# A change to a kernel

A Trainium2 kernel in raw Bass. Each change is traced through the code before it is run; then its result is given, and at the end why.

## The inputs

From the reference program:

~~~python
kernel_name = 'mk_hybrid_d1_jaxref_r4_f2c84c'
~~~

The reference program's inputs, by name, type and shape:

~~~text
L0_attn_a_X: float32 [4, 2048, 256]
L0_attn_a_q_proj: float32 [256, 256]
L0_attn_a_k_proj: float32 [256, 256]
L0_attn_a_v_proj: float32 [256, 256]
L0_attn_a_o_proj: float32 [256, 256]
L0_attn_b_W_k: float32 [256, 256]
L0_attn_b_W_v: float32 [256, 256]
L0_attn_b_W_c: float32 [256, 256]
L0_attn_b_leaky_key_beta: float32 [1, 16, 1, 1]
L0_attn_b_key_scale: float32 [1, 16, 1, 1]
L0_attn_b_v_coef: float32 [1, 16, 1, 1]
L0_attn_b_val_scale: float32 [1, 16, 1, 1]
L0_ffn_W_r: float32 [256, 256]
L0_ffn_W_k: float32 [256, 256]
L0_ffn_W_v: float32 [256, 256]
L0_ffn_mu_r: float32 [256]
L0_ffn_mu_k: float32 [256]
~~~

## The kernel

This version passes the check below. Parts that the changes do not touch are left out, as marked.

~~~python
from contextlib import ExitStack
import concourse.bass as bass
from concourse import mybir
F32 = mybir.dt.float32
BF16 = mybir.dt.bfloat16
I32 = mybir.dt.int32
ACT = mybir.ActivationFunctionType
ALU = mybir.AluOpType
AX_X = mybir.AxisListType.X
P = 128
B, S, D, H = 4, 2048, 256, 16
DK = D // H
KT = D // P
NT = S // P
CH = 512
NCH = S // CH
TB = CH // P
HG = 4
NHG = H // HG
VW = DK + 1
BL = CH // 32
EPS = 1e-5
NORM_EPS = 1e-10
SCALE = {"A": DK ** -0.5, "B": 1.0}
# ... lines 25 to 33 left out
for _runs, _part in ((K_RUNS, K_PART), (Q_RUNS, Q_PART)):
    assert all(_part[_r:_r + _n] == tuple(range(_p, _p + _n)) for _r, _p, _n in _runs)
# ... lines 36 to 39 left out
ATT = (("A", 0), ("A", 1), ("B", 0), ("B", 1), ("A", 2), ("A", 3), ("B", 2), ("B", 3))
NI = len(ATT) * NHG
def head_group():
    groups, sets = [], []
    for qc in range(NCH):
        d = TB * qc
        for kb in range(d + 1):
            g = len(groups)
            for half in range(2):
                groups.append([[(qc, kb, 2 * half + n, 0, CH, 0)] for n in range(2)])
            sets.append((g + 1, qc, kb, [(g + j // 2, j % 2, j, 0, CH, 0) for j in range(HG)], 2))
        g = len(groups)
        for half in range(2):
            groups.append([[(qc, d + 1, 2 * half + n, P, 3 * P, 0), (qc, d + 3, 2 * half + n, 3 * P, P, 3 * P)]
                           for n in range(2)])
        sets.append((g + 1, qc, d + 1, [(g + j // 2, j % 2, j, P, 3 * P, 0) for j in range(HG)], 0))
        sets.append((g + 1, qc, d + 3, [(g + j // 2, j % 2, j, 3 * P, P, 3 * P) for j in range(HG)], 2))
        g = len(groups)
        groups.append([[(qc, d + 2, 2 * n, 2 * P, 2 * P, 0), (qc, d + 2, 2 * n + 1, 2 * P, 2 * P, 2 * P)]
                       for n in range(2)])
        sets.append((g, qc, d + 2, [(g, j // 2, j, 2 * P, 2 * P, 2 * P * (j % 2)) for j in range(HG)], 1))
    return groups, sets
GROUPS, SETS = head_group()
NG = len(GROUPS)
NTOT = NI * NG
NS_BUF = 3
NP_BUF = 6
AHEAD = NS_BUF
HINT_AHEAD = 12
FRONT = -AHEAD - 1
FIRST_OF = [min(i for i, g in enumerate(GROUPS) if g[0][0][0] == qc) for qc in range(NCH)]
LAST_OF = [max(i for i, g in enumerate(GROUPS) if g[0][0][0] == qc) for qc in range(NCH)]
DIAG_OF = [min(i for i, g in enumerate(GROUPS) if g[0][0][0] == qc and g[0][0][1] == TB * qc) for qc in range(NCH)]
DIAG = [i for i, g in enumerate(GROUPS) if g[0][0][1] >= TB * g[0][0][0]]
KEY_LAST = [max(i for i, g in enumerate(GROUPS) if any(u[1] // TB == c for bk in g for u in bk)) for c in range(NCH)]
MAX_GB = 2
MAX_BUF = NS_BUF
MAX_PIECES = []
for _qb in range(NT):
    _n = _qb // TB + 1
    MAX_PIECES.append((_qb, 0, min(_n, MAX_GB)))
    if _n > MAX_GB:
        MAX_PIECES.append((_qb, MAX_GB, _n - MAX_GB))
NMP = len(MAX_PIECES)
MAX_HALF = sum(1 for _qb, _, _ in MAX_PIECES if _qb < NT // 2)
MAX_TURN = next(_i for _i in range(MAX_HALF + 1, NMP) if _i % MAX_BUF == 0 and MAX_PIECES[_i][2] < MAX_GB)
class Job:
    def __init__(self, kind, b, c, att, t0, off=None):
        self.kind, self.b, self.c, self.att, self.t0 = kind, b, c, att, t0
        self.off = off or OFFSETS[kind]
# ... lines 90 to 96 stand in the diff
T_M = {"load": -10, "o0": 0, "o1": 2, "ln": 3, "t0": 12, "t1": 14, "diff": 13, "shift": 16, "k0": 18, "k1": 20, "r0": 26,
       "r1": 28, "f0": 30, "f1": 32, "out": 34}
T_B = {"lnb": 32, "bt0": 40, "bt1": 46, "bk0": 48, "bk1": 50, "bv0": 52, "bv1": 54, "w": 55, "u": 57, "vt0": 59, "vt1": 61,
# ... lines 100 to 105 stand in the diff
OFFSETS = {"P": T_P, "MA": {**T_M, **T_B}, "MB": T_M}
def job_list():
    def start(k, c):
        return (k * NHG + c) * NG
    jobs = [Job("P", 0, c, 0, -90 + 14 * c, T_P0) for c in range(NCH)]
    for c in range(NCH):
        jobs.append(Job("P", 1, c, 1, start(0, c) + 2, {**T_P1, "load": -59} if c == 0 else T_P1))
    for k, b in ((1, 0), (2, 1), (5, 2), (6, 3)):
        jobs += [Job("MA", b, c, k + 1, start(k, c) + FRONT) for c in range(NCH)]
    for k, b in ((3, 0), (4, 1)):
        for c in range(NCH):
            jobs.append(Job("MB", b, c, k, start(k, c) + FRONT))
# ... lines 118 to 124 stand in the diff
FIRST_SLOT = -110
W_FIRST = (WQ, WK, WV)
W_LATER = (FR, FK, FV, BK, BV, WO, BC)
LAST_SLOT = NTOT + 140
def seg_at(slot):
    if slot < 1:
        return -1
    slot = min(slot, NTOT - 1)
    n, i = divmod(slot, NG)
    done = [qc for qc in range(NCH) if i > FIRST_OF[qc]]
    return n * NCH + len(done) - 1
class Part:
    def __init__(self, n, bank, before, seg):
        self.n, self.bank, self.before, self.seg = n, bank, before, seg
SIDE_BANKS = (4, 5, 6, 7)
def number_parts():
    order = sorted((j.t0 + j.off[name], i, seq, name)
                   for i, j in enumerate(JOBS) for seq, name in enumerate(PE_PARTS[j.kind])
                   if name != "flag" or j.c == NCH - 1)
    filled = {bk: 0 for bk in SIDE_BANKS}
    slots = []
    for n, (slot, i, _, name) in enumerate(order):
        seg = seg_at(slot)
        if slot < 0:
            bank = SIDE_BANKS[n % len(SIDE_BANKS)]
        elif slot >= NTOT:
            bank = 6 + n % 2
        else:
            bank = 7 - seg % 2
        JOBS[i].at[name] = Part(n, bank, filled[bank], seg + 1 if slot >= NTOT else seg)
        filled[bank] += 1
        slots.append((slot, bank))
    return slots
PART_SLOTS = number_parts()
def parts_before(bank, slot):
    return sum(1 for s, bk in PART_SLOTS if bk == bank and s < slot)
def number(kinds, what, of=lambda j: 1):
    n = 0
    for j in JOBS:
        if j.kind in kinds:
            j.at[what] = n
            n += of(j)
    return n
number(("P", "MA", "MB"), "job")
number(("MA", "MB"), "ffn")
number(("MA",), "ma")
number(("P",), "p")
number(("P", "MA"), "chan")
number(("P", "MA"), "unit", lambda j: 4 if j.kind == "P" else 2)
UNIT_STORES = [3 + 3 * (j.kind == "MA" and j.c == 0) for j in JOBS if j.kind != "MB"
               for _ in range(4 if j.kind == "P" else 2)]
NPARTS = 4
LN_ORDER = sorted((j.t0 + off, i, name) for i, j in enumerate(JOBS)
                  for name, off in j.off.items() if name in ("ln", "lnb"))
# ... lines 179 to 184 stand in the diff
    parts = [[next(j, None), j] for j in jobs]
    for slot in range(FIRST_SLOT, LAST_SLOT):
        main(slot)
        for p in parts:
            while p[0] is not None and p[0] <= slot:
                p[0] = next(p[1], None)
    assert all(p[0] is None for p in parts)
def hybrid_kernel(nc, t, out):
    with ExitStack() as ctx:
        def sb(name, shape, dt=F32):
            return ctx.enter_context(nc.sbuf_tensor(name, shape, dt))
        def sem(name):
            return ctx.enter_context(nc.semaphore(name))
        part_a = nc.dram_tensor("part_a", (2, 2, 3 * DK, H, S), BF16, kind="Internal").ap()
        part_b = nc.dram_tensor("part_b", (2, 3 * DK, H, S + 1), BF16, kind="Internal").ap()
        rows_d = nc.dram_tensor("max_rows", (3, HG * CH), BF16, kind="Internal").ap()
        o_d = nc.dram_tensor("o_chan", (2, KT, P, S), F32, kind="Internal").ap()
        x2_d = nc.dram_tensor("x_mid", (B, S, D), F32, kind="Internal").ap()
        wT = sb("wT", [P, 10, KT, D])
        k_st = sb("k_st", [P, HG, S], BF16)
        q_st = sb("q_st", [P, HG, S], BF16)
        v_st = sb("v_st", [P, 2, NT, H, VW])
        probs = sb("probs", [P, NP_BUF, 2 * CH])
        o_norm = sb("o_norm", [P, NCH, BL, 32])
        o_blk = sb("o_blk", [P, 2, CH])
        o_out = sb("o_out", [P, 2, CH])
        o_in = sb("o_in", [P, KT, CH])
        x_buf = sb("x_buf", [P, 2, TB, D])
# ... lines 213 to 244 left out
        n_max = sb("n_max", [P, NCH])
# ... lines 246 to 249 left out
        flags = {"A": sb("flags_a", [1, 2, H + 2 * NHG], I32), "B": sb("flags_b", [1, 1, H + 2 * NHG], I32)}
# ... lines 251 to 276 left out
        s_x = [sem(f"x_loaded{i}") for i in range(2)]
        s_x_out = [sem(f"x_stored{i}") for i in range(2)]
        s_ln = sem("norm_ready")
        s_part = sem("part_in_psum")
# ... lines 281 to 289 left out
        s_o_in = sem("o_chunk_loaded")
# ... lines 291 to 305 left out
        s_k = [sem(f"keys_loaded{c}") for c in range(NCH)]
        s_q = [sem(f"queries_loaded{c}") for c in range(NCH)]
# ... lines 308 to 312 left out
        s_ot = sem("o_channel_major")
# ... lines 314 to 318 left out
        def turned_bank(n, half):
            return 2 * ((n * NG + AHEAD - 1) % NS_BUF) + 1 if half else 1
        def flags_of(k):
            a, b = ATT[k]
            return flags[a][:, b % 2 if a == "A" else 0, :]
        def first_of_instance(slot):
            n, i = divmod(slot + AHEAD, NG)
            return n if i == 0 and 0 <= n < NI else None
        @block.sync
        def _(sp):
# ... lines 329 to 331 left out
            def load_weight(i):
                w = t["weights"][i]
                if i in (WO, BC):
                    for kt in range(KT):
                        for two in range(2):
                            src = w.rearrange("(m p) (k g j e) -> p m k g j e", p=P, k=KT, g=2, j=HG)[:, :, kt, two]
                            dst = w_nat[:, i].rearrange("p m (k j g e) -> p m k j g e", k=KT, j=HG, g=2)[:, :, kt, :, two]
                            for m in range(KT):
                                sp.dma_start(dst[:, m], src[:, m]).then_inc(s_w[i], 16)
                else:
                    sp.dma_start(w_nat[:, i], w.rearrange("(m p) d -> p m d", p=P)).then_inc(s_w[i], 16)
            def load_x(j):
                n = j.at["job"]
                if n >= 2:
                    left = JOBS[n - 2]
                    if left.kind == "P":
                        sp.wait_ge(s_ln, left.at["ln"] + 1)
                    else:
                        sp.wait_ge(s_x_out[n % 2], 16 * x_stores(n - 2))
                if j.kind == "MB":
                    sp.wait_ge(s_x_out[JOB["MA", j.b, j.c].at["job"] % 2], 16 * x_stores(JOB["MA", j.b, j.c].at["job"]))
                src = x2_v if j.kind == "MB" else x_d
                sp.dma_start(x_buf[:, n % 2], src[j.b, j.c]).then_inc(s_x[n % 2], 16)
            def x_stores(n):
                return sum(1 for j in JOBS[n % 2:n + 1:2] if j.kind != "P")
            def p_job(j):
                if j.b or j.c >= 2:
                    yield j.t0 + j.off["load"]
                    load_x(j)
                for i in range(4):
                    yield j.t0 + j.off[f"u{i}"] + j.off["store"]
                    u = j.at["unit"] + i
                    sp.wait_ge(s_low, u + 1)
                    for r in range(3):
                        sp.dma_start(part_a[j.b % 2, i % 2, r * DK:(r + 1) * DK, (i // 2) * 8:(i // 2 + 1) * 8,
                                            j.c * CH:(j.c + 1) * CH].rearrange("e h n -> h e n"),
                                     parts[:, u % NPARTS, r, :]).then_inc(s_store[u % NPARTS], 16)
# ... lines 369 to 374 stand in the diff
                sp.wait_ge(s_x2, 2 * (j.at["ffn"] + 1))
                dst = x2_v if j.kind == "MA" else out_d
                sp.dma_start(dst[j.b, j.c], x_buf[:, n % 2]).then_inc(s_x_out[n % 2], 16)
                if j.kind == "MB":
                    return
                for m in range(KT):
                    yield j.t0 + j.off["store"] + 2 * m
                    u = j.at["unit"] + m
                    sp.wait_ge(s_low, u + 1)
                    for r in range(3):
                        rows = part_b[j.b % 2, r * DK:(r + 1) * DK, m * 8:(m + 1) * 8, :].rearrange("e h n -> h e n")
                        sp.dma_start(rows[:, :, 1 + j.c * CH:1 + (j.c + 1) * CH],
                                     parts[:, u % NPARTS, r, :]).then_inc(s_store[u % NPARTS], 16)
                        if j.c == 0:
                            sp.dma_start(rows[:, :, 0:1], parts[:, u % NPARTS, r, 0:1],
                                         allow_slow_non_contiguous=True).then_inc(s_store[u % NPARTS], 16)
            def load_o(j):
                f = j.at["ffn"]
                if f >= 1:
# ... lines 394 to 399 stand in the diff
                n, qc = divmod(sg, NCH)
                k, hg = divmod(n, NHG)
                i = (k * KT + hg // 2) * NCH + qc
                sp.wait_ge(s_ot, i + 1)
                if k >= 2:
                    last = [j for j in FFN if ATT.index(("A" if j.kind == "MA" else "B", j.b)) == k - 2][-1]
                    sp.wait_ge(s_o_in, 32 * (last.at["ffn"] + 1))
                sp.dma_start(o_d[k % 2, hg // 2, :, qc * CH:(qc + 1) * CH], o_out[:, i % 2, :]).then_inc(s_o_out[i % 2], 16)
            def chunk_stored(k, c):
                a, b = ATT[k]
                j = JOB["P" if a == "A" else "MA", b, c]
                for u in range(j.at["unit"], j.at["unit"] + (4 if a == "A" else 2)):
                    sp.wait_ge(s_store[u % NPARTS], stored(u))
            def load_keys(n, c):
                k, hg = divmod(n, NHG)
                a, b = ATT[k]
                if n >= 1:
                    sp.wait_ge(s_scores, (n - 1) * NG + KEY_LAST[c] + 1)
                if hg == 0:
                    chunk_stored(k, c)
                src = part_a[b % 2, 1] if a == "A" else part_b[b % 2]
                for r, part, rows in K_RUNS:
                    sp.dma_start(k_st[r * DK:(r + rows) * DK, :, c * CH:(c + 1) * CH],
                                 src[part * DK:(part + rows) * DK, hg * HG:(hg + 1) * HG,
                                     c * CH:(c + 1) * CH]).then_inc(s_k[c], 16)
            def load_queries(n, c):
                k, hg = divmod(n, NHG)
                a, b = ATT[k]
                if n >= 1:
                    sp.wait_ge(s_scores, (n - 1) * NG + LAST_OF[c] + 1)
# ... lines 430 to 432 left out
                at = c * CH + (a == "B")
# ... lines 434 to 439 left out
            def place_maxima(n):
                k, hg = divmod(n, NHG)
                if hg == 0 and ATT[k][0] == "A":
                    sp.wait_ge(s_fl, ATT[k][1] + 1)
                if n == ATT.index(("B", 0)) * NHG:
                    sp.wait_ge(s_setup, 1)
                grp = sp.value_load(flags_of(k)[:, H + hg:H + hg + 1])
                with sp.If(grp > 0):
                    for c in range(NCH):
                        sp.wait_ge(s_q[c], 16 * (len(Q_RUNS) + 1) * (n + 1))
                    for j in range(HG):
                        flag = sp.value_load(flags_of(k)[:, hg * HG + j:hg * HG + j + 1])
                        with sp.If(flag > 0):
                            for half in range(2):
                                sp.wait_ge(s_mx["row"], 2 * (n * HG + j) + half + 1)
                                rows = q_st[MROW:KROWS, j, half * (S // 2):(half + 1) * (S // 2)]
                                for r in range(3):
                                    sp.dma_start(rows[r:r + 1].rearrange("o (t q) -> o t q", t=NT // 2),
                                                 m_part[half][r][:, :]).then_inc(s_mx[f"placed{half}"], 16)
                        with sp.Else():
                            sp.sem_inc(s_mx["placed0"], 48)
                            sp.sem_inc(s_mx["placed1"], 48)
                with sp.Else():
                    sp.sem_inc(s_mx["placed0"], 48 * HG)
                    sp.sem_inc(s_mx["placed1"], 48 * HG)
            FFN = [j for j in JOBS if j.kind != "P"]
            loads = {}
            for n in range(NI):
                k, hg = divmod(n, NHG)
                for c in range(NCH):
                    free = [(n - 1) * NG + g[c] - AHEAD + 1 if n else FIRST_SLOT for g in (LAST_OF, KEY_LAST)]
                    j = JOB["P" if ATT[k][0] == "A" else "MA", ATT[k][1], c]
                    there = FIRST_SLOT if hg else j.t0 + (j.off["u3"] + j.off["store"] if j.kind == "P" else j.off["store"] + 2) + 2
                    loads.setdefault(max(free[0], there), []).append((load_queries, n, c))
                    loads.setdefault(max(free[1], there), []).append((load_keys, n, c))
            def main(slot):
                for load, n, c in loads.get(slot, ()):
                    load(n, c)
                n = first_of_instance(slot)
# ... lines 479 to 488 stand in the diff
                         allow_slow_non_contiguous=True).then_inc(s_par, 16)
            sp.dma_start(mu[:, 1, :], t["mu_k"].rearrange("(k p) -> p k", p=P),
                         allow_slow_non_contiguous=True).then_inc(s_par, 16)
            col = "a h b c -> h (a b c)"
            row = "a h b c -> (a b c) h"
            sp.dma_start(head_col[:, 0:1], t["beta"].rearrange(col)).then_inc(s_par, 16)
            sp.dma_start(head_col[:, 1:2], t["v_coef"].rearrange(col)).then_inc(s_par, 16)
            sp.dma_start(head_col[:, 2:3], t["key_scale"].rearrange(col)).then_inc(s_par, 16)
            sp.dma_start(head_row[:, :], t["val_scale"].rearrange(row)).then_inc(s_par, 16)
            load_weight(WO)
            load_weight(BC)
            sp.wait_ge(s_rows_set, 1)
            sp.dma_start(rows_d, q_st[0:3, 0, :]).then_inc(s_rows, 16)
            sp.wait_ge(s_rows, 16)
            interleaved([p_job(j) if j.kind == "P" else m_job(j) for j in JOBS], main)
            for i in range(2):
                sp.wait_ge(s_x_out[i], 16 * sum(1 for j in JOBS[i::2] if j.kind != "P"))
        @block.gpsimd
        def _(pool):
            steps = [0]
            def step(ins):
                steps[0] += 1
                ins.then_inc(s_pool, 1)
            def settle():
                pool.wait_ge(s_pool, steps[0])
            step(pool.memset(ident[:, :], 0.0))
            settle()
            step(pool.affine_select(out=ident[:, :], in_=ident[:, :], compare_op=ALU.not_equal, fill=1.0, base=0,
# ... lines 517 to 558 left out
            def p_job(j):
                if j.c == 0:
                    yield j.t0 + j.off["u0"]
                    if j.att >= 2:
                        pool.wait_ge(s_pv, (j.att - 1) * NHG * NG)
                    pool.memset(v_st[0:1, j.att % 2, 0, :, DK:VW], 1.0).then_inc(s_one, 1)
                for i in range(4):
                    yield j.t0 + j.off[f"u{i}"] + 2
                    low_part(j.at["unit"] + i)
            def m_job(j):
                f = j.at["ffn"]
                yield j.t0 + j.off["diff"]
                earlier = [i for i in JOBS if i.t0 < j.t0]
                if f >= 1:
                    pool.wait_ge(s_part, [i for i in earlier if i.kind != "P"][-1].at["r1"].n + 1)
                if any(i.kind == "P" for i in earlier):
                    pool.wait_ge(s_part, [i for i in earlier if i.kind == "P"][-1].at["n"].n + 1)
# ... lines 576 to 579 left out
                for m in range(KT):
                    yield j.t0 + j.off["k1"] + 1 + 2 * m
                    pool.wait_ge(*emptied(j.at[f"k{m}"]))
                    pool.tensor_tensor(buf_u[:, m, :], buf_u[:, m, :], buf_u[:, m, :], ALU.mult).then_inc(s_kact, 1)
                if j.kind == "MB":
                    return
                n = j.at["ma"]
                for m in range(KT):
                    yield j.t0 + j.off["bk1"] + 1 + 2 * m
                    pool.wait_ge(s_kblk, 2 * n + m + 1)
                    pool.wait_ge(s_part, j.at["r1"].n + 1)
                    pool.tensor_tensor(buf_a[:, m, :], k_blk[:, m, :], k_blk[:, m, :], ALU.mult).then_inc(s_ksq, 1)
                for m in range(KT):
                    yield j.t0 + j.off["w"] + m
# ... lines 594 to 596 left out
                for i in range(2):
                    yield j.t0 + j.off[f"vt{i}"] + 1
# ... lines 599 to 601 left out
                yield j.t0 + j.off["vb"]
                pool.wait_ge(s_vfac, n + 1)
                dst = v_st[:, j.att % 2, TB * j.c:TB * (j.c + 1), :, 0:DK]
                src = buf_v[:, :, :].rearrange("p t (h e) -> p t h e", e=DK)
                fac = v_fac[:, :].rearrange("p (t h) -> p t h", t=TB).unsqueeze(3).to_broadcast([P, TB, H, DK])
                last = pool.tensor_tensor(dst, src, fac, ALU.mult)
# ... lines 608 to 612 left out
                for m in range(KT):
                    yield j.t0 + j.off["low"] + 2 * m
                    low_part(j.at["unit"] + m)
            def mask(g):
                n, i = divmod(g, NG)
# ... lines 618 to 622 left out
                elif kb == 1:
# ... lines 624 to 630 left out
            def main(slot):
                g = slot + 2
                if 0 <= g < NTOT and g % NG in DIAG:
                    mask(g)
            interleaved([p_job(j) if j.kind == "P" else m_job(j) for j in JOBS], main)
        @block.scalar
        def _(act):
# ... lines 638 to 644 left out
            def setup():
                yield JOBS[1].t0
# ... lines 647 to 655 left out
            def p_job(j):
                if j.b == 0:
                    for kt in range(KT):
                        yield j.t0 + j.off[f"t{kt}"]
                        part = j.at[f"t{kt}"]
                        act.wait_ge(s_part, part.n + 1)
                        nc.scalar.copy(xT[:, j.at["chan"] % 2, kt, :], ps[:, part.bank, :]).then_inc(s_side[part.bank], 1)
                for i in range(4):
                    yield j.t0 + j.off[f"u{i}"]
                    u, part = j.at["unit"] + i, j.at[f"u{i}"]
                    act.wait_ge(s_part, part.n + 1)
# ... lines 667 to 669 left out
                for i in range(2):
                    yield j.t0 + j.off[f"v{i}"]
                    part = j.at[f"v{i}"]
                    act.wait_ge(s_part, part.n + 1)
                    dst = v_st[:, j.att % 2, TB * j.c + 2 * i:TB * j.c + 2 * i + 2, :, 0:DK]
                    src = ps[:, part.bank, :].rearrange("p (t h e) -> p t h e", t=2, e=DK)
                    nc.scalar.copy(dst, src).then_inc(s_side[part.bank], 1)
            def m_job(j):
                for m in range(KT):
                    yield j.t0 + j.off[f"k{m}"]
                    part = j.at[f"k{m}"]
                    act.wait_ge(s_part, part.n + 1)
                    nc.scalar.activation(buf_u[:, m, :], ps[:, part.bank, :], ACT.Relu).then_inc(s_side[part.bank], 1)
                for i in range(2):
                    yield j.t0 + j.off[f"r{i}"]
                    part = j.at[f"r{i}"]
                    act.wait_ge(s_part, part.n + 1)
                    earlier = [o for o in JOBS if o.t0 < j.t0 and o.kind == "MA"]
# ... lines 688 to 693 left out
                if j.kind == "MB":
                    return
                for m in range(KT):
                    yield j.t0 + j.off[f"bv{m}"]
                    part = j.at[f"bv{m}"]
                    act.wait_ge(s_part, part.n + 1)
# ... lines 700 to 702 left out
                for i in range(2):
                    yield j.t0 + j.off[f"vt{i}"]
                    part = j.at[f"vt{i}"]
                    act.wait_ge(s_part, part.n + 1)
                    nc.scalar.copy(buf_v[:, 2 * i:2 * i + 2, :].rearrange("p t d -> p (t d)"),
                                   ps[:, part.bank, :]).then_inc(s_side[part.bank], 1)
            def main(slot):
# ... lines 710 to 716 left out
                nc.scalar.activation(probs[:, g % NP_BUF, :], ps[:, bk:bk + 2, :].rearrange("p a n -> p (a n)"), ACT.Exp,
                                     scale=SCALE[ATT[g // (NHG * NG)][0]]).then_inc(s_probs, 1)
            interleaved([setup()] + [p_job(j) if j.kind == "P" else m_job(j) for j in JOBS], main)
        @block.tensor
        def _(pe):
# ... lines 722 to 745 left out
            def setup(slot):
                if slot == JOBS[1].t0:
                    for n, i in enumerate(W_LATER):
                        weight(len(W_FIRST) + n, i)
                if slot == JOBS[3].t0:
# ... lines 751 to 760 left out
            def turn(part, src, kt):
# ... lines 762 to 764 left out
                last.then_inc(s_part, 1)
            def project_channels(part, w, m, src):
# ... lines 767 to 770 left out
                last.then_inc(s_part, 1)
            def project_tokens(part, w, half, src):
# ... lines 773 to 778 left out
                last.then_inc(s_part, 1)
            def p_job(j, at):
                src = xT[:, j.at["chan"] % 2]
                for kt in range(KT):
                    if at == j.off[f"t{kt}"]:
                        pe.wait_ge(s_ln, j.at["ln"] + 1)
                        turn(j.at[f"t{kt}"], xn, kt)
                for i in range(4):
                    if at == j.off[f"u{i}"]:
                        for kt in range(KT):
                            pe.wait_ge(*emptied(j.at[f"t{kt}"]))
                        if j is JOBS[0]:
                            pe.wait_ge(s_wt, len(W_FIRST))
                        project_channels(j.at[f"u{i}"], WQ + i % 2, i // 2, src)
                for i in range(2):
                    if at == j.off[f"v{i}"]:
                        project_tokens(j.at[f"v{i}"], WV, i, src)
                if at == j.off["n"]:
                    part = j.at["n"]
                    if j is JOBS[0]:
                        pe.wait_ge(s_const, 2)
                    pe.wait_ge(s_sq, 4 * (j.at["p"] + 1))
                    free_bank(part)
                    for i in range(4):
                        last = pe.matmul(ps[32 * i:32 * (i + 1), part.bank, :], head_sel[:, :],
                                         squares[:, 2 * (i % 2) + i // 2, :], start=True, stop=True)
                    last.then_inc(s_part, 1)
                if at == j.off["flag"] and j.c == NCH - 1:
                    part = j.at["flag"]
                    pe.wait_ge(s_flc, j.b + 1)
                    free_bank(part)
                    pe.matmul(ps[0:1, part.bank, 0:P], n_top[:, :], ident[:, :], start=True,
                              stop=True).then_inc(s_part, 1)
            def m_job(j, at):
                f = j.at["ffn"]
                for i in range(2):
# ... lines 815 to 821 stand in the diff
                        pe.wait_ge(s_ln, j.at["ln"] + 1)
                        turn(j.at[f"t{kt}"], xn, kt)
                for m in range(KT):
                    if at == j.off[f"k{m}"]:
                        pe.wait_ge(s_xk, f + 1)
                        project_channels(j.at[f"k{m}"], FK, m, buf_k)
                for i in range(2):
                    if at == j.off[f"r{i}"]:
                        pe.wait_ge(s_xr, f + 1)
                        project_tokens(j.at[f"r{i}"], FR, i, buf_a)
                for i in range(2):
                    if at == j.off[f"f{i}"]:
                        pe.wait_ge(s_kact, 2 * (f + 1))
                        project_tokens(j.at[f"f{i}"], FV, i, buf_u)
                if j.kind == "MB":
                    return
                src = xT[:, j.at["chan"] % 2]
                for kt in range(KT):
                    if at == j.off[f"bt{kt}"]:
                        pe.wait_ge(s_ln, j.at["lnb"] + 1)
                        turn(j.at[f"bt{kt}"], xn, kt)
                for w, name in ((BK, "bk"), (BV, "bv")):
                    for m in range(KT):
                        if at == j.off[f"{name}{m}"]:
                            for kt in range(KT):
                                pe.wait_ge(*emptied(j.at[f"bt{kt}"]))
                            project_channels(j.at[f"{name}{m}"], w, m, src)
                for i in range(2):
                    if at == j.off[f"vt{i}"]:
# ... lines 851 to 858 left out
                        last.then_inc(s_part, 1)
# ... lines 860 to 888 left out
            def flagged(n):
# ... lines 890 to 892 left out
                for j in range(HG):
                    with body(f"check{j}"):
                        if j == 0 and n:
                            pe.wait_ge(s_probs, n * NG)
# ... lines 897 to 904 left out
                with body("masked"):
                    end = (n + 1) * NG - AHEAD
                    pe.wait_ge(s_mx["placed0"], 48 * HG * (n + 1))
                    slots(n * NG - AHEAD, end - HINT_AHEAD, True)
# ... lines 909 to 911 left out
            def scores(g, masked):
                n, i = divmod(g, NG)
                qc = GROUPS[i][0][0][0]
                if masked and i == AHEAD - 1:
                    pe.wait_ge(s_mx["row"], 2 * HG * (n + 1))
                if masked and i == FIRST_OF[NCH // 2]:
# ... lines 918 to 920 left out
                if i == FIRST_OF[qc]:
                    pe.wait_ge(s_q[qc], 16 * (len(Q_RUNS) + 1) * (n + 1))
                if i == DIAG_OF[qc]:
                    pe.wait_ge(s_k[qc], 16 * len(K_RUNS) * (n + 1))
                for bank, units in enumerate(GROUPS[i]):
                    o = ps[:, 2 * (g % NS_BUF) + bank, :]
                    for qc, kb, j, q0, w, col in units:
                        mask = masked and kb >= TB * qc
                        last = matmul(o[:, col:col + w], k_st[0:KROWS, j, kb * P:(kb + 1) * P],
                                      q_st[0:KROWS, j, qc * CH + q0:qc * CH + q0 + w], start=True, stop=not mask,
# ... lines 931 to 935 left out
            def values_there(n, qc):
                k, hg = divmod(n, NHG)
                a, b = ATT[k]
                if hg:
                    return
                if a == "A":
                    for i in range(2):
                        pe.wait_ge(*emptied(JOB["P", b, qc].at[f"v{i}"]))
                    if qc == 0:
                        pe.wait_ge(s_one, b + 1)
                else:
                    pe.wait_ge(s_vb, JOB["MA", b, qc].at["ma"] + 1)
            def products(slot):
                n, i = divmod(slot, NG)
                k, hg = divmod(n, NHG)
                for at, qc, kb, units, freed in SETS:
                    if at != i:
                        continue
                    sg = n * NCH + qc
# ... lines 955 to 958 left out
                    if kb == TB * qc:
                        values_there(n, qc)
                    bank = 6 + sg % 2
                    if kb == 0:
                        if parts_before(bank, slot):
                            pe.wait_ge(s_side[bank], parts_before(bank, slot))
                        if sg >= 2:
                            pe.wait_ge(s_o, sg - 1)
                    for grp, half, j, q0, w, col in units:
                        p = probs[:, (n * NG + grp) % NP_BUF, half * CH + col:half * CH + col + w]
                        last = pe.matmul(ps[32 * j:32 * j + VW, bank, q0:q0 + w],
                                         v_st[:, k % 2, kb, hg * HG + j, :], p,
                                         start=(kb == 0), stop=(kb >= TB * qc), skip_group_check=True)
                    if freed:
                        last.then_inc(s_pv, freed)
            def slots(first, end, masked):
                for slot in range(first, end):
# ... lines 976 to 980 left out
                    for j in JOBS:
# ... lines 982 to 987 left out
            def flag_hint(n):
                k, hg = divmod(n, NHG)
                if n == NI or (hg == 0 and ATT[k][0] == "A"):
# ... lines 991 to 994 left out
            for n in range(NI):
                k, hg = divmod(n, NHG)
                if hg == 0 and ATT[k][0] == "A":
                    pe.wait_ge(s_fl, ATT[k][1] + 1)
# ... lines 999 to 1004 left out
                if to_flagged is not None:
                    branch.branch_hint(to_flagged)
                nc.switch_bb(f"heads{n}_plain", parent=from_start)
                end = (n + 1) * NG - AHEAD
                slots(n * NG - AHEAD, end - HINT_AHEAD, False)
# ... lines 1010 to 1014 left out
            for n in range(NI):
# ... lines 1016 to 1018 left out
        def _(dve):
# ... lines 1020 to 1067 left out
            def copy_out(part, dst):
                dve.wait_ge(s_part, part.n + 1)
                nc.vector.tensor_copy(dst, ps[:, part.bank, :]).then_inc(s_side[part.bank], 1)
            def x_there(j):
                n = j.at["job"]
                dve.wait_ge(s_x[n % 2], 16 * (n // 2 + 1))
# ... lines 1074 to 1081 left out
                    step(nc.vector.tensor_tensor(left, src, high, ALU.subtract))
                    settle()
                nc.vector.tensor_copy(mid, left).then_inc(s_rest, 1)
            def params():
                yield FIRST_SLOT
                dve.wait_ge(s_par, 6 * 16)
                nc.vector.tensor_scalar(head_col[:, 2:3], head_col[:, 2:3], KEY_SCALE_MAX / EXP_SCALING, None,
                                        ALU.min).then_inc(s_hp_dve, 1)
                yield JOBS[3].t0
                dve.wait_ge(s_hp_ps, 1)
                for kt in range(KT):
                    step(nc.vector.tensor_copy(decay[:, kt:kt + 1], ps[:, 0, 2 * kt:2 * kt + 1]))
                    step(nc.vector.tensor_copy(v_coef[:, kt:kt + 1], ps[:, 0, 2 * kt + 1:2 * kt + 2]))
                    step(nc.vector.tensor_scalar(v_rest[:, kt:kt + 1], ps[:, 0, 2 * kt + 1:2 * kt + 2], -1.0, 1.0, ALU.mult,
                                                 ALU.add))
                step(nc.vector.tensor_copy(k_scale[:, :], ps[:, 0, 4:8]))
                step(nc.vector.tensor_copy(v_scale[:, :], ps[:, 1, 0:H]))
                row = nw_u[0:1, 0:H]
                step(nc.vector.tensor_copy(row, ps[0:1, 2, 0:H]))
                settle()
                step(nc.vector.tensor_tensor(nw_u[0:1, H:2 * H], row, row, ALU.mult))
                settle()
                step(nc.vector.tensor_scalar(flags["B"][:, 0, 0:H], nw_u[0:1, H:2 * H], SAFE, None, ALU.is_gt))
                step(nc.vector.tensor_reduce(fl_any[:, :], nw_u[0:1, H:2 * H].rearrange("o (g j) -> o g j", j=HG), AX_X,
                                             ALU.max))
                settle()
                step(nc.vector.tensor_scalar(flags["B"][:, 0, H:H + NHG], fl_any[:, :], SAFE, None, ALU.is_gt))
                step(nc.vector.tensor_scalar(flags["B"][:, 0, H + NHG:H + 2 * NHG], fl_any[:, :], SAFE, None, ALU.is_le))
# ... lines 1110 to 1116 stand in the diff
                if j.b > 0:
                    for kt in range(KT):
                        yield j.t0 + j.off[f"t{kt}"]
                        copy_out(j.at[f"t{kt}"], xT[:, j.at["chan"] % 2, kt, :])
                for i in range(4):
                    yield j.t0 + j.off[f"u{i}"]
                    u, part = j.at["unit"] + i, j.at[f"u{i}"]
                    dve.wait_ge(s_high, 4 * j.at["p"] + i + 1)
                    split(u, ps[:, part.bank, :], part)
                    if i == 0:
                        ffn = [o for o in JOBS if o.t0 < j.t0 and o.kind != "P"]
                        if ffn:
                            dve.wait_ge(s_part, ffn[-1].at["r1"].n + 1)
                        if j.at["p"]:
                            dve.wait_ge(s_part, [o for o in JOBS if o.t0 < j.t0 and o.kind == "P"][-1].at["n"].n + 1)
                    high = parts[:, u % NPARTS, 0, :]
                    nc.vector.tensor_tensor(squares[:, i, :], high, high, ALU.mult).then_inc(s_sq, 1)
                yield j.t0 + j.off["n"]
                part = j.at["n"]
                dve.wait_ge(s_part, part.n + 1)
                nc.vector.tensor_reduce(n_max[:, j.c:j.c + 1], ps[:, part.bank, :], AX_X,
                                        ALU.max).then_inc(s_side[part.bank], 1)
                if j.c < NCH - 1:
                    return
                dve.wait_ge(*emptied(part))
                nc.vector.tensor_reduce(n_top[:, :], n_max[:, :], AX_X, ALU.max).then_inc(s_flc, 1)
                yield j.t0 + j.off["flag"]
                part = j.at["flag"]
                dve.wait_ge(s_part, part.n + 1)
# ... lines 1146 to 1162 left out
            def m_job(j):
# ... lines 1164 to 1167 left out
                for i in range(2):
                    yield j.t0 + j.off[f"o{i}"]
                    x_there(j)
                    part = j.at[f"o{i}"]
                    dve.wait_ge(s_part, part.n + 1)
# ... lines 1173 to 1175 left out
                yield j.t0 + j.off["ln"]
                normalize(j)
                for kt in range(KT):
                    yield j.t0 + j.off[f"t{kt}"]
                    copy_out(j.at[f"t{kt}"], xf[:, kt, 1:CH + 1])
                earlier = [i for i in JOBS if i.t0 < j.t0]
                if f >= 1:
                    dve.wait_ge(s_part, [i for i in earlier if i.kind != "P"][-1].at["r1"].n + 1)
                if any(i.kind == "P" for i in earlier):
                    dve.wait_ge(s_part, [i for i in earlier if i.kind == "P"][-1].at["n"].n + 1)
                dve.wait_ge(*emptied(j.at["t1"]))
                step(nc.vector.tensor_tensor(buf_a[:, 1, :], xf[:, 1, 1:CH + 1], xf[:, 1, 0:CH], ALU.subtract))
                yield j.t0 + j.off["shift"]
# ... lines 1189 to 1196 left out
                if j.c < NCH - 1:
# ... lines 1198 to 1200 left out
                for i in range(2):
                    yield j.t0 + j.off[f"f{i}"]
                    part = j.at[f"f{i}"]
                    dve.wait_ge(s_part, part.n + 1)
# ... lines 1205 to 1213 left out
                if j.kind == "MB":
                    return
                normalize(j)
                for kt in range(KT):
                    yield j.t0 + j.off[f"bt{kt}"]
                    copy_out(j.at[f"bt{kt}"], xT[:, j.at["chan"] % 2, kt, :])
                for m in range(KT):
                    yield j.t0 + j.off[f"bk{m}"]
                    part = j.at[f"bk{m}"]
                    dve.wait_ge(s_part, part.n + 1)
# ... lines 1224 to 1227 left out
                    if m == KT - 1 and j.c < NCH - 1:
                        step(nc.vector.tensor_copy(k_last[:, :], kT[:, :, CH - 1]))
                    nc.vector.transpose(k_blk[:, m, :], kT[:, m, :]).then_inc(s_kblk, 1)
                yield j.t0 + j.off["u"]
# ... lines 1232 to 1236 left out
                if j.c < NCH - 1:
# ... lines 1238 to 1240 left out
                yield j.t0 + j.off["klen"]
# ... lines 1242 to 1254 left out
                yield j.t0 + j.off["vlen"]
# ... lines 1256 to 1261 left out
                yield j.t0 + j.off["split"]
# ... lines 1263 to 1306 left out
            def maxima(n):
                k, hg = divmod(n, NHG)
                if hg == 0 and ATT[k][0] == "A":
                    dve.wait_ge(s_fl, ATT[k][1] + 1)
# ... lines 1311 to 1315 left out
                            row_maxima(n, j)
                        with dve.Else():
                            dve.sem_inc(s_mx["scores"], NMP)
                            dve.sem_inc(s_mx["turned"], 2)
                            dve.sem_inc(s_mx["used"], NMP)
                            dve.sem_inc(s_mx["col"], 2)
                            dve.sem_inc(s_mx["step"], 6)
                            dve.sem_inc(s_mx["row"], 2)
                with dve.Else():
                    dve.sem_inc(s_mx["scores"], NMP * HG)
                    dve.sem_inc(s_mx["turned"], 2 * HG)
                    dve.sem_inc(s_mx["used"], NMP * HG)
                    dve.sem_inc(s_mx["col"], 2 * HG)
                    dve.sem_inc(s_mx["step"], 6 * HG)
                    dve.sem_inc(s_mx["row"], 2 * HG)
            def take(n, qc):
                k, hg = divmod(n, NHG)
                sg = n * NCH + qc
                dve.wait_ge(s_pv, n * NG + LAST_OF[qc] + 1)
                nc.vector.transpose(o_blk[:, sg % 2, :], ps[:, 6 + sg % 2, :]).then_inc(s_o, 1)
                dve.wait_ge(s_o, sg + 1)
                o = o_blk[:, sg % 2, :].rearrange("p (t e) -> p t e", e=32)
                step(nc.vector.tensor_scalar(den[:, :], o[:, :, DK], 1.0e-37, None, ALU.max))
                settle()
                step(nc.vector.reciprocal(rec[:, :], den[:, :]))
                settle()
                step(nc.vector.tensor_tensor(o_norm[:, qc, :, (hg % 2) * DK:(hg % 2 + 1) * DK], o[:, :, 0:DK],
                                             rec[:, :].unsqueeze(2).to_broadcast([P, BL, DK]), ALU.mult))
# ... lines 1344 to 1352 stand in the diff
                    maxima(n)
                n, i = divmod(slot, NG)
                if 0 <= n < NI and i in LAST_OF:
                    take(n, LAST_OF.index(i))
            interleaved([params()] + [p_job(j) if j.kind == "P" else m_job(j) for j in JOBS], main)
_WEIGHTS = ["L0_attn_a_q_proj", "L0_attn_a_k_proj", "L0_attn_a_v_proj", "L0_attn_a_o_proj", "L0_ffn_W_r", "L0_ffn_W_k",
            "L0_ffn_W_v", "L0_attn_b_W_k", "L0_attn_b_W_v", "L0_attn_b_W_c"]
_OTHERS = {"X": "L0_attn_a_X", "beta": "L0_attn_b_leaky_key_beta", "key_scale": "L0_attn_b_key_scale",
           "v_coef": "L0_attn_b_v_coef", "val_scale": "L0_attn_b_val_scale", "mu_r": "L0_ffn_mu_r",
           "mu_k": "L0_ffn_mu_k"}
def kernel(**inputs):
    import numpy as _np
    import concourse.bacc as _bacc
    from concourse import mybir as _mybir
    from concourse.bass_utils import run_bass_kernel_spmd as _run
    nc = _bacc.Bacc("TRN2", target_bir_lowering=False, num_devices=1)
    arrays, aps = {}, {}
    for name in _WEIGHTS + list(_OTHERS.values()):
        a = _np.ascontiguousarray(inputs[name])
        arrays[f"in_{name}"] = a
        aps[name] = nc.dram_tensor(f"in_{name}", a.shape, _mybir.dt.from_np(a.dtype), kind="ExternalInput").ap()
    out = nc.dram_tensor("out_0", (B, S, D), F32, kind="ExternalOutput").ap()
    tensors = {short: aps[name] for short, name in _OTHERS.items()}
    tensors["weights"] = [aps[name] for name in _WEIGHTS]
    hybrid_kernel(nc, tensors, out)
    r = _run(nc, [arrays], core_ids=[0])
    return r.results[0]["out_0"]
~~~

## The check

Each version is built for the chip and then run in the instruction-level simulator with its race detector on. The run must end, and the outputs must be finite and agree with the reference within bounds. A version can fail by a data race, a semaphore race, a deadlock, NaN or inf, wrong values, a read of memory that it has not written, or a refusal by the build. The simulator fills memory that was never written with NaN and refuses most reads of bytes that still belong to an earlier tile.

## Change 1, to the kernel above

~~~diff
--- before.py
+++ after.py
@@ -90,7 +90,7 @@
         self.at = {}
 T_P = {"load": -10, "ln": 0, "t0": 8, "t1": 12, "u0": 14, "u1": 16, "u2": 18, "u3": 20, "v0": 22, "v1": 24, "n": 28,
        "flag": 31, "store": 4}
-T_P0 = {"load": -10, "ln": 0, "t0": 6, "t1": 8, "u0": 14, "u1": 16, "u2": 18, "u3": 20, "v0": 22, "v1": 24, "n": 28,
+T_P0 = {"load": -16, "ln": -5, "t0": 6, "t1": 8, "u0": 14, "u1": 16, "u2": 18, "u3": 20, "v0": 22, "v1": 24, "n": 28,
         "flag": 31, "store": 4}
 T_P1 = {"load": -10, "ln": 0, "t0": 8, "t1": 10, "u0": 13, "u1": 18, "u2": 20, "u3": 22, "v0": 24, "v1": 26, "n": 30,
         "flag": 33, "store": 4}
@@ -100,6 +100,7 @@
        "klen": 58, "vlen": 64, "split": 91, "vb": 75, "low": 94, "store": 98}
 T_END = {"load": -10, "o0": 0, "o1": 2, "ln": 2, "t0": 9, "t1": 11, "diff": 10, "shift": 13, "k0": 16, "k1": 18, "r0": 20,
          "r1": 22, "f0": 25, "f1": 27, "out": 30}
+T_LAST = {**T_END, "o_load": -4}
 PE_PARTS = {"P": ("t0", "t1", "u0", "u1", "u2", "u3", "v0", "v1", "n", "flag"),
             "MB": ("o0", "o1", "t0", "t1", "k0", "k1", "r0", "r1", "f0", "f1")}
 PE_PARTS["MA"] = PE_PARTS["MB"] + ("bt0", "bt1", "bk0", "bk1", "bv0", "bv1", "vt0", "vt1")
@@ -118,7 +119,7 @@
             jobs.append(Job("P", b + 2, c, k + 1, start(k, c) + 29))
     jobs += [Job("MB", 2, c, 7, start(7, c) + FRONT) for c in range(NCH - 1)]
     jobs.append(Job("MB", 2, NCH - 1, 7, start(7, NCH - 2) + 32, T_END))
-    jobs += [Job("MB", 3, c, 7, start(7, 3) + (16, 37, 58, 82)[c], T_END) for c in range(NCH)]
+    jobs += [Job("MB", 3, c, 7, start(7, 3) + (10, 24, 45, 69)[c], {**T_LAST, "load": -4} if c == 2 else T_LAST) for c in range(NCH)]
     jobs.sort(key=lambda j: j.t0)
     return jobs
 JOBS = job_list()
@@ -179,6 +180,8 @@
 for _n, (_, _i, _name) in enumerate(LN_ORDER):
     JOBS[_i].at[_name] = _n
 JOB = {(j.kind, j.b, j.c): j for j in JOBS}
+LAST_JOB = JOB["MB", B - 1, NCH - 1]
+assert LAST_JOB is JOBS[-1]
 def stored(u):
     return 16 * sum(UNIT_STORES[u % NPARTS:u + 1:NPARTS])
 def interleaved(jobs, main):
@@ -369,6 +372,8 @@
             def m_job(j):
                 yield j.t0 + j.off["load"]
                 load_x(j)
+                if "o_load" in j.off:
+                    yield j.t0 + j.off["o_load"]
                 load_o(j)
                 yield j.t0 + j.off["out"]
                 n = j.at["job"]
@@ -394,6 +399,8 @@
                     sp.wait_ge(s_part, FFN[f - 1].at["o1"].n + 1)
                 k = ATT.index(("A" if j.kind == "MA" else "B", j.b))
                 for m in range(KT):
+                    if j is LAST_JOB and m == KT - 1:
+                        continue
                     sp.wait_ge(s_o_out[j.c % 2], 16 * ((k * KT + m) * (NCH // 2) + j.c // 2 + 1))
                     sp.dma_start(o_in[:, m, :], o_d[k % 2, m, :, j.c * CH:(j.c + 1) * CH]).then_inc(s_o_in, 16)
             def store_o(sg):
@@ -479,10 +486,11 @@
                 if n is not None:
                     place_maxima(n)
                 n, i = divmod(slot - 2, NG)
-                if 0 <= n < NI and i in LAST_OF and n % 2:
+                if 0 <= n < NI and i in LAST_OF and n % 2 and (n, i) != (NI - 1, NG - 1):
                     store_o(n * NCH + LAST_OF.index(i))
-            for c in range(2):
-                load_x(JOB["P", 0, c])
+            load_x(JOB["P", 0, 0])
+            sp.wait_ge(s_x[0], 16)
+            load_x(JOB["P", 0, 1])
             for i in (FR, FK, FV, BK, BV):
                 load_weight(i)
             sp.dma_start(mu[:, 0, :], t["mu_r"].rearrange("(k p) -> p k", p=P),
@@ -815,7 +823,11 @@
                     if at == j.off[f"o{i}"]:
                         if f == 0:
                             pe.wait_ge(s_wt, 10)
-                        pe.wait_ge(s_o_in, 32 * (f + 1))
+                        if j is LAST_JOB:
+                            pe.wait_ge(s_o_in, 32 * f + 16)
+                            pe.wait_ge(s_ot, len(ATT) * KT * NCH)
+                        else:
+                            pe.wait_ge(s_o_in, 32 * (f + 1))
                         project_tokens(j.at[f"o{i}"], WO if j.kind == "MA" else BC, i, o_in)
                 for kt in range(KT):
                     if at == j.off[f"t{kt}"]:
@@ -1110,7 +1122,9 @@
                 settle()
                 dve.sem_inc(s_setup, 1)
             def p_job(j):
-                yield j.t0
+                yield j.t0 + j.off["ln"]
+                if j.b == 0 and j.c:
+                    dve.wait_ge(s_part, JOB["P", 0, j.c - 1].at["t1"].n + 1)
                 x_there(j)
                 statistics(j, 0, TB)
                 normalize(j)
@@ -1344,9 +1358,13 @@
                 if hg % 2:
                     i = (k * KT + hg // 2) * NCH + qc
                     settle()
-                    if i >= 2:
+                    dst = o_out[:, i % 2, :]
+                    if sg == NI * NCH - 1:
+                        dve.wait_ge(s_part, JOBS[-2].at["o1"].n + 1)
+                        dst = o_in[:, KT - 1, :]
+                    elif i >= 2:
                         dve.wait_ge(s_o_out[i % 2], 16 * (i // 2))
-                    nc.vector.transpose(o_out[:, i % 2, :], o_norm[:, qc, :, :].rearrange("p t e -> p (t e)")).then_inc(s_ot, 1)
+                    nc.vector.transpose(dst, o_norm[:, qc, :, :].rearrange("p t e -> p (t e)")).then_inc(s_ot, 1)
             def main(slot):
                 n = first_of_instance(slot)
                 if n is not None:
~~~

### Trace

1. The hunks, in order.
 - `T_P0`: `load` -10 to -16, `ln` 0 to -5.
 - `T_LAST`: a new table, `T_END` plus `o_load` -4.
 - The four `MB,3` jobs start at offsets 10, 24, 45, 69 instead of 16, 37, 58, 82. This touches part numbers, banks 6/7, `s_part` and `s_side`.
 - `LAST_JOB` with an assert.
 - SP `m_job`: `load_o` may come later than `load_x`.
 - `load_o`: the last job skips m=1 (`o_in`, `s_o_in`).
 - SP main: the last `store_o` is dropped. SP start: a wait on `s_x[0]` sits between two loads.
 - PE: `o{i}` of the last job waits on `s_o_in` and `s_ot`.
 - DVE `p_job`: starts at `ln`, with a new `s_part` wait.
 - DVE take: the last transpose goes to `o_in[:, 1, :]`.

2. Early LayerNorm. The b=0 jobs have t0 -90, -76, -62, -48, so ln falls at -95, -81, -67, -53. Is `xn` overwritten while PE still turns the previous chunk? For c=1 the previous t1 is at -82, and the added wait is `dve.wait_ge(s_part, JOB["P", 0, j.c - 1].at["t1"].n + 1)`. PE signals on its last turn matmul, and the Trainium skill (TensorE page) states that matmuls complete in program order, so t0 is covered too. That t1 needs `s_ln` of job c-1, already issued by DVE, and, for c=2 and c=3, a side bank last emptied by DVE's own `split` of a `u` part, issued before this wait. There is no cycle.

3. `LN_ORDER` and DVE order. Both use t0+ln: -95, -81, -67, -53, then 2 for `P,1,0`. Other P tables have ln 0, so the new yield equals the old one. Job 3's ln (-53) now precedes params at -48. The bodies of `statistics` and `normalize` are left out, so scratch sharing with `nw_u` cannot be traced.

4. x loads. c=2 loads at -78 and waits `s_ln` for job 0; c=3 at -64 waits for job 1; `P,1,0` loads at 2-59=-57 and waits for job 2. Each awaited ln is issued independently of the later load. The startup `sp.wait_ge(s_x[0], 16)` follows exactly one DMA on that semaphore; the next increment (job 2) is issued later by the same SP. DVE params wait for `s_par` 96, which SP still issues after the load. This only delays.

5. Slots of the final jobs. Groups per qc are 5, 13, 21, 29, so NG=68, FIRST_OF is 0, 5, 18, 39 and LAST_OF is 4, 17, 38, 67. Relative to start(7,3), `store_o` runs at 6, 19, 40. `load_o` runs at 6, 20, 41, 65. In slot 6, main precedes the job generators, so the store is issued first, and `load_o` waits on `s_o_out` for its completion. c=1 and c=2 come after their stores.

6. Can `load_x` stall SP for ever? Loads are at 0, 14, 41, 59; outs are at 40, 54, 75, 99. c=2 reuses the buffer of c=0: out 40, load 41. c=3 reuses that of c=1: out 54, load 59. c=0 and c=1 reuse jobs whose outs are at -72+34=-38 and -36+30=-6. With the old `load` -10, c=2 would load at 35, before out 40; the override to -4 closes that.

7. Is `o_in` overwritten while read? `load_o` waits for the previous o1: these are at -34, 12, 26, 47, against loads at 6, 20, 41, 65. All are issued earlier by PE.

8. Part order. c0: o 10,12, t 19,21, k 26,28, r 30,32, f 35,37. c1: o 24,26, t 33,35, k 40,42, r 44,46, f 49,51. Slot 35 has two parts, c0.f0 and c1.t1. The sort key uses the job index, PE iterates `for j in JOBS`, and `interleaved` keeps list order, so numbering, filling and draining agree.
 c2: o 45,47, t 54,56, k 61,63, r 65,67, f 70,72. c3: o 69,71, then t 78. The interleave o0, f0, o1, f1 has distinct slots.

9. Closer spacing and shared buffers.
 - `buf_a`/`buf_k`: c1 diff at 34 waits for c0 r1 (32), after both k parts in PE order.
 - `buf_u`: ACT's Relu of c1 k0 waits for `s_part` of a part at 40, which follows c0 f1 at 37.
 - `xn`: c1 ln at 26 follows the o1 wait (26), after c0 t1 (21); for c3, 71 against 56.
 - Sigmoid result: ACT writes c1 r0 at 44. PE's r0 needs `s_xr`, from DVE's shift at 37. In the same slot c0 f1 is listed first, so the read is issued earlier; exact waits there are left out, as are lines 688 to 693.

10. PSUM banks. Last instance, slots 19 to 39: seg 126, side bank 7, products in bank 6. From 40: seg 127, side bank 6, products in bank 7. Products at 40 wait for side parts on bank 7 before slot 40, the last being c0 f1 at 37, drained by DVE before take(126) at 38. c1 k0 at 40 uses bank 6, which take(126) reads; its part carries seg 127. The body of `free_bank` is left out, but the fields are renumbered with the slots. From 68 on, banks alternate 6 and 7 with seg 128, which stands for the last take. That take at 67 needs `s_pv` from products at 67, not any later part.

11. The direct last transpose. sg=127, k=7, hg=3, i=(14+1)*4+3=63. It writes `o_in[:, 1, :]`, [128, 512] F32, the shape of an `o_out` half. Does c=2's matmul still read it? `dve.wait_ge(s_part, JOBS[-2].at["o1"].n + 1)` names c=2 (t0 45, before 69), and its o1 at 47 precedes 67. PE had waited for the full `s_o_in`, so c=2's DMA write is complete too. The preceding `settle()` covers `o_norm`. The skipped `continue` leaves no DMA writing that half.

12. PE counts. All earlier jobs give 32*f, and the last m=0 load adds 16: `32 * f + 16` is exactly the total. `s_ot` gets 8*2*4=64, equal to `len(ATT) * KT * NCH`, and the 64th is this transpose. The m=0 load waits on `s_o_out[1]` for 16*(14*2+1+1)=480, supplied by i=59; the dropped i=63 is awaited nowhere printed. The `store_o` wait on `s_o_in` uses only k-2 jobs. DVE at 67 waits for o1 of c=2, PE at 69 waits for DVE: no cycle.

13. Values. The value formerly sent through `o_out`, `o_d` and `o_in` lands in the same m=1 position for c=3, with no layout change.

14. Weighing. The riskiest new access is DVE's write of `o_in[:, 1, :]`, closed by the `JOBS[-2]` o1 wait before it and the `s_ot` wait of 64 after it. What remains is left-out scratch handling around the earlier LayerNorm and the tighter jobs. The forecast is that the version passes.

Verdict before the run: it passes the check (chance of passing: 84 in 100).

### Result

The version passed the check. It also gave the right result on a Trainium2 chip.

## Why change 1 passed

A near version deadlocked:

~~~text
DeadlockException: Deadlock detected!
simulate(): machine quiescent with 5 timeline(s) still parked — deadlock:
  Core 0: SP waits for an instruction of its own.
  The program has branches, so an instruction said to be still to come may never run.
  Core 0: SP is stuck at I-4872 (EventSemaphore, just before kernel.py:357): x_stored0 (Sem124) is 288 and must be >= 304. SP I-4883 (DMACopy, kernel.py:382) would add 16, but comes 7 instructions after this wait, on the same engine; 1 more instruction would add to it.
[cut]
~~~

From that version to this one:

~~~diff
--- before.py
+++ after.py
@@ -120,5 +120,5 @@
     jobs += [Job("MB", 2, c, 7, start(7, c) + FRONT) for c in range(NCH - 1)]
     jobs.append(Job("MB", 2, NCH - 1, 7, start(7, NCH - 2) + 32, T_END))
-    jobs += [Job("MB", 3, c, 7, start(7, 3) + (10, 24, 43, 69)[c], T_LAST) for c in range(NCH)]
+    jobs += [Job("MB", 3, c, 7, start(7, 3) + (10, 24, 45, 69)[c], {**T_LAST, "load": -4} if c == 2 else T_LAST) for c in range(NCH)]
     jobs.sort(key=lambda j: j.t0)
     return jobs
~~~

The tightest point is SP's own queue. `load_x` for the `MB` job of b=3, c=2 reuses the `x_buf` half of c=0 and runs `sp.wait_ge(s_x_out[n % 2], 16 * x_stores(n - 2))`. SP itself must issue the store that meets this wait, at c=0's `out` slot, 10+30=40 after `start(7, 3)`. The load must therefore come later in SP's program. Here it comes at 45-4=41.

The near version had c=2 at 43 with `load` -10, slot 33, so SP reached the wait seven slots before its own store. The message says exactly this: `x_stored0` is 288, must be >= 304, and the SP DMACopy that would add 16 comes after the wait on the same engine. The differing line needs both edits: 45-10=35 and 43-4=39 both still fall before 40 (neither was run). c=3 needs no override: its load at 59 follows c=1's out at 54.

The other new path, DVE's transpose into `o_in[:, KT - 1, :]`, is held by the wait on `JOBS[-2].at["o1"]` before it and PE's `s_ot` wait of 64 after it. The deciding rule comes from the code and the message: a wait cannot be met by a later instruction of the same in-order queue.

The trace in hindsight. Step 6 decided it: "With the old `load` -10, c=2 would load at 35, before out 40" is the near version's fault, apart from its start at 43. Step 6 credits the override, but the move to 45 is needed as well. Step 14 names the `o_in` write as riskiest, while the near run broke at step 6's wait; steps 11 and 12 close that write correctly, 64 and 32*f+16 included. Steps 3, 9 and 10 lean on left-out bodies (`statistics`, `normalize`, the ACT waits around `r`, `free_bank`); the passing run settles those doubts for the check, and the chip result was right as well.

To carry over. When job offsets in an interleaved DMA queue are shifted, compute for each reused buffer the slot of the load's wait and the slot of the store that the same engine issues to satisfy it; the store must come first.
